# Conditioned low-rank layers, then shared, routed and final per-sample expert layers

A Trainium2 kernel in raw Bass, and a series of changes to it. Each change is traced through the code, then its result is given.

The kernel folds two conditioned linear layers into one matrix and one bias per sample; PE applies the matrix to 256 tokens per sample, and ACT and DVE add the bias to give x2. It then runs 16 shared units, 32 routed units and 8 final-layer units, each made of gate and up products on PE, a GELU on ACT (a SiLU in the final layer), a gating product on DVE, a split into high and low parts, and a down product on PE. Operands of the large products are split into a rounded high part by ACT or DVE and a remainder by Pool or DVE, and the split products are accumulated in PSUM. Gate results alternate between two PSUM banks and up results rotate over four (three in the final layer), apart from the final layer's last unit, while the split hidden values rotate over four SBUF slots. Every engine issues its own instruction stream, and counted semaphores such as `up_ready`, `act_done`, `prod_done`, `h_hi_done`, `h_lo_done` and `down_done` order them.

## The inputs

The reference program's inputs, by name, type and shape:

~~~text
x: float32 [8, 256, 128]
cond_8: float32 [8, 8]
L0_cond_weight: float32 [8, 128, 128]
L0_cond_mask: float32 [128, 128]
L0_cond_bias: float32 [128]
L1_cond_W_base: float32 [128, 128]
L1_cond_b_base: float32 [128]
L1_cond_As: float32 [8, 16, 128]
L1_cond_Bs: float32 [8, 128, 16]
L2_cond_skill_gate: float32 [8, 128, 512]
L2_cond_skill_up: float32 [8, 128, 512]
L2_cond_skill_down: float32 [8, 512, 128]
L2_cond_shared_gate: float32 [128, 512]
L2_cond_shared_up: float32 [128, 512]
L2_cond_shared_down: float32 [512, 128]
L3_cond_W_up: float32 [8, 256, 128]
L3_cond_b_up: float32 [8, 256]
L3_cond_W_gate: float32 [8, 256, 128]
L3_cond_b_gate: float32 [8, 256]
L3_cond_W_down: float32 [8, 128, 256]
L3_cond_b_down: float32 [8, 128]
~~~

## The kernel

This version passes the check below. Parts that the changes do not touch are left out, as marked.

~~~python
from contextlib import ExitStack
import numpy as np
import concourse.bass as bass
from concourse import mybir
F32 = mybir.dt.float32
F32R = mybir.dt.float32r
I32 = mybir.dt.int32
ALU = mybir.AluOpType
ACT = mybir.ActivationFunctionType
AX_X = mybir.AxisListType.X
P = 128
B, S, D = 8, 256, 128
E = 8
RANK = 16
LORA_SCALE = 32.0 / RANK
I_MOE = 512
H_L3 = 256
TOKENS = B * S
PAIR = 2 * S
PAIRS = B // 2
SLAB = 3 * 256
SLAB_GU = 512
WIDE = 2 * SLAB_GU + 256
RAW_AT = SLAB_GU
DOWN_AT = 2 * SLAB_GU
HALVES = I_MOE // 256
SLABS_EXPERTS = E * HALVES
SLABS_L3 = E
MOE_LAYER_SCALE = 1.0 / 12
TBLK = D // RANK
UNITS_SHARED = PAIRS * 4
UNITS_ROUTED = B * 4
PREPS = UNITS_ROUTED + B
R0 = UNITS_SHARED
T0 = UNITS_SHARED + UNITS_ROUTED
W_SLOTS = 4
H_SLOTS = 4
DOWN_LAG = 3
ACC_AT = 2
ACC_BIAS = 2
WARM_UP = (256, 256, 128)
HI_UNIT = {2: 0, 3: 1, 5: 2, 6: 3, 8: 4, 9: 5, 10: 6, 11: 7}
# ... lines 43 to 45 left out
BIAS_POOL_Q = 1
BIAS_DVE_Q = 8
POOL_SUMS = (0, 1, 2, 4)
FINISHED = (3, 5, 6, 7)
DMA = 16
C_COND = 0
C_ROW = C_COND + B * E
C_DIAG = C_ROW + B
C_RANK = C_DIAG + B * RANK
C_VECS = C_RANK + E
C_W = C_VECS + 2 + 5 * E
C_COLS = C_W + 2 * P
def build(nc, x_first, first_in, second_in, third_in, fourth_in, x_rest, slabs_moe, slabs_l3, slabs_shared, outT):
    with ExitStack() as ctx:
        def sb(name, shape, dt=F32):
            return ctx.enter_context(nc.sbuf_tensor(name, shape, dt))
        def bank(name):
            return ctx.enter_context(nc.psum_tensor(name, [P, 512], F32))
        def sem(name):
            return ctx.enter_context(nc.semaphore(name))
        slabs = sb("slabs", [P, SLABS_EXPERTS + SLABS_L3, WIDE])
        sh_raw = sb("sh_raw", [P, HALVES * SLAB])
        scratch = slabs[:, SLABS_EXPERTS + 3:, :].rearrange("p s w -> p (s w)")
        taken = [0]
        def early(*shape):
            n = int(np.prod(shape))
            at = taken[0]
            taken[0] += n
            part = scratch[:, at:at + n]
            return part if len(shape) == 1 else part.rearrange("p (a b) -> p a b", b=shape[1])
        x_res = sb("x_res", [P, TOKENS])
        cond_all = sb("cond_all", [P, C_COLS])
# ... lines 78 to 95 left out
        a_bias_y = sb("a_bias_y", [P, B])
        w0_b = early(B, P)
        r1_b = early(B, P)
        m_b = early(B, P)
        c_b = sb("c_b", [P, B])
        x_hi = sb("x_hi", [P, TOKENS], F32R)
# ... lines 102 to 114 left out
        w_sum = sb("w_sum", [P, B])
        w_norm = sb("w_norm", [P, 2, B])
        w_part = sb("w_part", [P, 2, B])
        w_rest = sb("w_rest", [P, 2, B])
        w_route = sb("w_route", [P, 2 * B])
        slab_at = sb("slab_at", [1, PREPS], I32)
        bias_prod = sb("bias_prod", [P, 5, B, E])
        bias_b = sb("bias_b", [P, 5, B])
        sh_hi = sb("sh_hi", [P, HALVES * SLAB], F32R)
        sh_lo = sb("sh_lo", [P, HALVES * SLAB], F32R)
        w_gu = sb("w_gu", [P, W_SLOTS, 2 * SLAB_GU], F32R)
        dn_hi = sb("dn_hi", [P, W_SLOTS, 256], F32R)
        dn_lo = sb("dn_lo", [P, W_SLOTS, 256], F32R)
        h_act = sb("h_act", [P, 2, 512])
        h_pair = sb("h_pair", [P, H_SLOTS, 2, 512], F32R)
        h_hi, h_lo = h_pair[:, :, 0, :], h_pair[:, :, 1, :]
        out_part = sb("out_part", [P, 2, S])
        table_first = sb("table_first", [P, 2])
        gate_ps = [bank("gate0"), bank("gate1")]
        up_ps = [bank("up0"), bank("up1"), bank("up2"), bank("up3")]
        acc_ps = ctx.enter_context(nc.psum_tensor("acc", [P, 2 * 512], F32))
        l3_up = [up_ps[0], up_ps[1], up_ps[3]]
        last_gate = [gate_ps[1][:, 0:S], gate_ps[0][:, 0:S]]
        last_up = [up_ps[1][:, 0:S], acc_ps[:, 512 + S:1024]]
        m_first_banks = [up_ps[0][:, 0:P], gate_ps[0][:, 0:P]]
        m_banks = [None, gate_ps[1][:, 0:S], up_ps[1][:, 0:S], acc_ps[:, S:2 * S]]
        d_first, d_second, d_third, d_fourth, d_x, d_x_rest = (
            sem(n) for n in ("d_first", "d_second", "d_third", "d_fourth", "d_x", "d_x_rest"))
        d_expert = [sem(f"d_expert{e}") for e in range(E)]
        d_l3 = [sem(f"d_l3_{k}") for k in range(E // 2)]
        d_gu = [sem(f"d_gu{k}") for k in range(W_SLOTS)]
        moe_hi, moe_lo = sem("moe_hi"), sem("moe_lo")
        l3_hi, l3_lo = sem("l3_hi"), sem("l3_lo")
        d_shared = [sem("d_shared0"), sem("d_shared1")]
        d_out, half_added = sem("d_out"), sem("half_added")
        dve_step, zeros_ready = sem("dve_step"), sem("zeros_ready")
        scaled_ready, bias_prod_ready = sem("scaled_ready"), sem("bias_prod_ready")
        bw_ready, base_ready = sem("bw_ready"), sem("base_ready")
        pool_step = sem("pool_step")
        top1_ready, top2_ready, second_ready, hit_ready, key_ready, first_ready = (
            sem(n) for n in ("top1_ready", "top2_ready", "second_ready", "hit_ready", "key_ready", "first_ready"))
        sum_ready, total_ready, scale_ready, route_ready = (
            sem(n) for n in ("sum_ready", "total_ready", "scale_ready", "route_ready"))
        w0_sum, lora_sum = sem("w0_sum"), sem("lora_sum")
        w0_ready, r1_ready = sem("w0_ready"), sem("r1_ready")
        m_sum, m_ready = sem("m_sum"), sem("m_ready")
        r1_first, m_first_sum, m_first = sem("r1_first"), sem("m_first_sum"), sem("m_first")
        a_bias_sum, a_bias_ready, c_sum = sem("a_bias_sum"), sem("a_bias_ready"), sem("c_sum")
        x2_first_sum, x2_sum, x2_ready, x2_hi_half, x2_hi, x2_lo = (
            sem(n) for n in ("x2_first_sum", "x2_sum", "x2_ready", "x2_hi_half", "x2_hi", "x2_lo"))
        shift_ready, exp_ready, table_ready = sem("shift_ready"), sem("exp_ready"), sem("table_ready")
        sh_hi_ready, sh_lo_ready = sem("sh_hi_ready"), sem("sh_lo_ready")
        gate_ready, up_ready = sem("gate_ready"), sem("up_ready")
        act_done, prod_done = sem("act_done"), sem("prod_done")
        h_hi_done, h_lo_done = sem("h_hi_done"), sem("h_lo_done")
        down_done = sem("down_done")
        acc_read = sem("acc_read")
        wd_hi_done, wd_lo_done = sem("wd_hi_done"), sem("wd_lo_done")
        biased, summed, finished = sem("biased"), sem("summed"), sem("finished")
        x3_hi, x3_lo = sem("x3_hi"), sem("x3_lo")
        block = ctx.enter_context(nc.Block())
        def acc(group, n):
            return acc_ps[:, bass.ds((group % 2) * 512, n)]
        def l3_acc(t):
            return (acc(0, S), acc(1, S), up_ps[2][:, 0:S], acc(0, S), up_ps[3][:, 0:S], gate_ps[1][:, 0:S],
                    gate_ps[0][:, 0:S], up_ps[0][:, 0:S])[t]
        def slab_of(engine, q):
            return engine.value_load(slab_at[0:1, bass.ds(q, 1)], min_val=0,
                                     max_val=(SLABS_EXPERTS + SLABS_L3 - 1) * WIDE)
        def slab_cols(at, offset, n):
            return slabs_flat[:, bass.ds(at + offset, n)]
        def hi_part(first, n):
            return slabs[:, first:first + n, 0:SLAB_GU]
        def raw_part(first, n):
            return slabs[:, first:first + n, RAW_AT:RAW_AT + SLAB_GU]
        def x2_ps(b):
            if b < 2:
                return up_ps[2 + b][:, 0:S]
            return acc_ps[:, 512 + (b % 2) * S:512 + (b % 2 + 1) * S]
        def h_of(u):
            return up_ps[u % 4][:] if u < T0 else l3_up[(u - T0) % 3][:]
        def rows(ap, b):
            return ap.unsqueeze(1).to_broadcast([P, b, ap.shape[-1]])
        slabs_flat = slabs[:].rearrange("p s w -> p (s w)")
        @block.sync
        def _(sp):
            sp.dma_start(cond_all[:, :], first_in).then_inc(d_first, DMA)
            sp.dma_start(second_sb[:, :, :], second_in).then_inc(d_second, DMA)
            sp.dma_start(third_sb[:, :, :], third_in).then_inc(d_third, DMA)
            sp.dma_start(fourth_sb[:, :, :], fourth_in).then_inc(d_fourth, DMA)
            sp.dma_start(x_res[:, 0:PAIR], x_first).then_inc(d_x, DMA)
            sp.dma_start(sh_raw[:, 0:SLAB], slabs_shared[0]).then_inc(d_shared[0], DMA)
            sp.dma_start(sh_raw[:, SLAB:], slabs_shared[1]).then_inc(d_shared[1], DMA)
            sp.dma_start(x_res[:, PAIR:], x_rest).then_inc(d_x_rest, DMA)
            for e in range(E):
                sp.dma_start(slabs[:, 2 * e:2 * e + 2, RAW_AT:], slabs_moe[:, 2 * e:2 * e + 2, :]).then_inc(d_expert[e], DMA)
            for k in range(E // 2):
                if k == 1:
                    sp.wait_ge(x2_sum, PAIRS - 1)
                first = SLABS_EXPERTS + 2 * k
                sp.dma_start(slabs[:, first:first + 2, RAW_AT:], slabs_l3[:, 2 * k:2 * k + 2, :]).then_inc(d_l3[k], DMA)
            sp.wait_ge(table_ready, 1)
            sp.wait_ge(moe_lo, E)
            for q in range(PREPS):
                if q == UNITS_ROUTED:
# ... lines 220 to 234 left out
        def _(pe):
            def mm(out, lhsT, rhs, start, stop):
                return nc.tensor.matmul(out, lhsT, rhs, start=start, stop=stop)
            def split_product(out, a_hi, a_lo, b_hi, b_lo, start=True, stop=True):
                mm(out, a_hi, b_hi, start, False)
                mm(out, a_hi, b_lo, False, False)
                return mm(out, a_lo, b_hi, False, stop)
            pe.wait_ge(zeros_ready, 1)
            for n in WARM_UP:
                mm(acc_ps[:, 0:n], zeros[:], zeros[:, 0:1].to_broadcast([P, n]), True, True)
            for k in range(TBLK):
                if k == 0:
                    pe.wait_ge(d_first, DMA)
                elif k == 2:
                    pe.wait_ge(d_second, DMA)
                elif k == 6:
                    pe.wait_ge(d_third, DMA)
                block_sum = mm(up_ps[2 + k // 4][:, (k % 4) * P:(k % 4 + 1) * P], w_l0_blocks[k], y_diag, True, True)
                if k % 4 == 3:
                    block_sum.then_inc(w0_sum, 1)
            def lora(out, first_b, n):
                mm(out, lora_a, lora_bw[:, first_b:first_b + n, :].rearrange("p b o -> p (b o)"),
                   True, True).then_inc(lora_sum, 1)
            pe.wait_ge(bw_ready, 1)
            lora(gate_ps[0][:, 0:S], 0, 2)
            pe.wait_ge(d_fourth, DMA)
            mm(acc_ps[:, 512:512 + B], lora_aT, bias_l0.to_broadcast([P, B]), True, True).then_inc(a_bias_sum, 1)
            pe.wait_ge(bw_ready, 2)
            lora(gate_ps[1][:], 2, 4)
            def first_matrix():
                pe.wait_ge(w0_ready, 2)
                for b in range(2):
                    pe.wait_ge(r1_first, b + 1)
                    mm(m_first_banks[b], w0_b[:, b, :], r1_b[:, b, :], True, True).then_inc(m_first_sum, 1)
            def matrix(p):
                pe.wait_ge(r1_ready, 2)
                pe.wait_ge(w0_ready, 4)
                if p == 3:
                    pe.wait_ge(acc_read, ACC_BIAS)
                for b in (2 * p, 2 * p + 1):
                    at = (b % 2) * P
                    last = mm(m_banks[p][:, at:at + P], w0_b[:, b, :], r1_b[:, b, :], True, True)
                last.then_inc(m_sum, 1)
            first_matrix()
            pe.wait_ge(bw_ready, 3)
            lora(up_ps[1][:, 0:S], 6, 2)
            pe.wait_ge(base_ready, 1)
            pe.wait_ge(a_bias_ready, 1)
            mm(acc_ps[:, 0:B], base_i[:], bias_l0.to_broadcast([P, B]), True, False)
            mm(acc_ps[:, 0:B], lora_bT, a_bias_y[:], False, True).then_inc(c_sum, 1)
            pe.wait_ge(d_x, DMA)
            def first_x2():
                pe.wait_ge(w0_ready, 4)
                for b in range(2):
                    pe.wait_ge(m_first, b + 1)
                    mm(x2_ps(b), m_b[:, b, :], x_res[:, b * S:(b + 1) * S], True, True).then_inc(x2_first_sum, 1)
            def x2(p):
                pe.wait_ge(m_ready, p)
# ... lines 293 to 298 left out
                for k in range(2):
                    b = 2 * p + k
                    last = mm(x2_ps(b), m_b[:, b, :],
                              x_res[:, b * S:(b + 1) * S], True, True)
                last.then_inc(x2_sum, 1)
            def gate_free(u):
                if u >= 2:
                    pe.wait_ge(act_done, u - 1 if u <= T0 + 1 else T0 + 2 * (u - 1 - T0))
            def up_free(u):
                if u in (2, 3):
                    pe.wait_ge(x2_ready, 1)
                    pe.wait_ge(x2_lo, 1)
                elif u >= T0:
                    pe.wait_ge(h_lo_done, (T0 - 3, T0 - 2, T0)[u - T0] if u < T0 + 3 else u - 2)
                elif u >= 4:
                    pe.wait_ge(h_lo_done, u - 3)
            def up_bank(u):
                return up_ps[u % 4] if u < T0 else l3_up[(u - T0) % 3]
            def shared_up(p, c):
                u = 4 * p + c
                gate_free(u)
                up_free(u)
                at = (c // 2) * SLAB + (c % 2) * P
                tok = bass.ds(p * PAIR, PAIR)
                for out, off, done in ((gate_ps[c % 2], 0, gate_ready), (up_ps[c], 256, up_ready)):
                    w = slice(at + off, at + off + P)
                    split_product(out[:], sh_hi[:, w], sh_lo[:, w], x_hi[:, tok], x_lo[:, tok]).then_inc(done, 1)
            def first_shared_up():
                pe.wait_ge(x2_hi_half, 1)
                pe.wait_ge(x2_hi, 1)
                parts = ((gate_ps[0], slice(0, P), gate_ready), (up_ps[0], slice(256, 256 + P), up_ready))
                for out, w, _ in parts:
                    mm(out[:], sh_hi[:, w], x_hi[:, 0:PAIR], True, False)
                pe.wait_ge(sh_lo_ready, 1)
                for out, w, _ in parts:
                    mm(out[:], sh_lo[:, w], x_hi[:, 0:PAIR], False, False)
                pe.wait_ge(x2_lo, 1)
                for out, w, done in parts:
                    mm(out[:], sh_hi[:, w], x_lo[:, 0:PAIR], False, True).then_inc(done, 1)
            def hidden_split(u):
                pe.wait_ge(h_hi_done, u + 1)
                pe.wait_ge(h_lo_done, u + 1)
            def acc_bank_free(group):
                pe.wait_ge(acc_read, group + 1)
            def shared_down(p, c):
# ... lines 344 to 349 left out
                if u == 4:
                    pe.wait_ge(x2_ready, PAIRS)
                    pe.wait_ge(x2_lo, PAIRS)
                at = (c // 2) * SLAB + SLAB_GU + (c % 2) * P
                w = slice(at, at + P)
                split_product(acc(p, 512), sh_hi[:, w], sh_lo[:, w], h_hi[:, c, :], h_lo[:, c, :],
                              c == 0, c == 3).then_inc(down_done, 1)
            def weights_here(q):
                pe.wait_ge(d_gu[q % W_SLOTS], (q // W_SLOTS + 1) * DMA)
            def gate_up_split(q, off):
                slot = q % W_SLOTS
                return (w_gu[:, slot, off:off + P], w_gu[:, slot, SLAB_GU + off:SLAB_GU + off + P])
            def slab_up(u, q, b):
                gate_free(u)
                up_free(u)
                weights_here(q)
                tok = slice(b * S, (b + 1) * S)
                for out, off, done in ((gate_ps[u % 2], 0, gate_ready), (up_bank(u), 256, up_ready)):
                    for c in range(2):
                        w_hi, w_lo = gate_up_split(q, off + c * P)
                        last = split_product(out[:, c * S:(c + 1) * S], w_hi, w_lo, x_hi[:, tok], x_lo[:, tok])
                    last.then_inc(done, 1)
            def slab_down(u, q, out, start, stop):
                hidden_split(u)
                pe.wait_ge(wd_hi_done, q + 1)
                pe.wait_ge(wd_lo_done, q + 1)
                for c in range(2):
                    w = slice(c * P, (c + 1) * P)
                    h = slice(c * S, (c + 1) * S)
                    last = split_product(out, dn_hi[:, q % W_SLOTS, w], dn_lo[:, q % W_SLOTS, w],
                                         h_hi[:, u % H_SLOTS, h], h_lo[:, u % H_SLOTS, h],
                                         start and c == 0, stop and c == 1)
                last.then_inc(down_done, 1)
# ... lines 383 to 390 left out
                def both(c, start, stop):
                    w, h = slice(c * P, (c + 1) * P), slice(c * S, (c + 1) * S)
                    return mm(acc(b, 512), dn_hi[:, q % W_SLOTS, w], h_pair[:, slot, :, h], start, stop)
                def low(c):
                    w, h = slice(c * P, (c + 1) * P), slice(c * S, (c + 1) * S)
                    mm(acc(b, S), dn_lo[:, q % W_SLOTS, w], h_hi[:, slot, h], False, False)
# ... lines 397 to 407 left out
            for u in range(1, UNITS_SHARED):
                p, c = u // 4, u % 4
                if p == 0:
                    pe.wait_ge(sh_hi_ready, c // 2 + 1)
                    pe.wait_ge(sh_lo_ready, c // 2 + 1)
                    pe.wait_ge(m_ready, 2)
                if c == 0:
# ... lines 415 to 427 left out
            def l3_down(t):
                if t < 2:
                    acc_bank_free(PAIRS + B + t)
                elif t == 2:
                    pe.wait_ge(h_lo_done, T0 - 1)
                elif t == 3:
                    pe.wait_ge(biased, 1)
                elif t == 4:
                    pe.wait_ge(h_lo_done, T0 + 6)
                else:
                    pe.wait_ge(act_done, T0 + 2 * (B - 1) + t - 4)
                slab_down(T0 + t, UNITS_ROUTED + t, l3_acc(t), True, True)
# ... lines 440 to 453 left out
            def last_down():
                t = B - 1
                pe.wait_ge(wd_hi_done, PREPS)
                pe.wait_ge(wd_lo_done, PREPS)
                for c in range(2):
                    pe.wait_ge(h_hi_done, T0 + t + 1 + c)
                    pe.wait_ge(h_lo_done, T0 + t + 1 + c)
                    w = slice(c * P, (c + 1) * P)
                    h = slice(c * S, (c + 1) * S)
                    last = split_product(l3_acc(t), dn_hi[:, t % 4, w], dn_lo[:, t % 4, w],
                                         h_hi[:, t % 4, h], h_lo[:, t % 4, h], c == 0, c == 1)
                last.then_inc(down_done, 1)
# ... lines 466 to 480 left out
        def _(act):
# ... lines 482 to 489 left out
            def round_shared(k):
                act.wait_ge(d_shared[k], DMA)
                at = slice(k * SLAB, (k + 1) * SLAB)
                nc.scalar.activation(sh_hi[:, at], sh_raw[:, at], ACT.Copy).then_inc(sh_hi_ready, 1)
            def round_x2(p):
                act.wait_ge(x2_sum, p)
                for b in (2 * p, 2 * p + 1):
                    last = nc.scalar.activation(x_hi[:, b * S:(b + 1) * S], x2_ps(b), ACT.Identity, bias=c_b[:, b:b + 1])
                last.then_inc(x2_hi, 1)
# ... lines 499 to 507 left out
            def gelu(u):
                act.wait_ge(gate_ready, u + 1)
                if u >= 2:
                    act.wait_ge(prod_done, u - 1)
                nc.scalar.activation(h_act[:, u % 2, :], gate_ps[u % 2][:], ACT.Gelu_apprx_tanh).then_inc(act_done, 1)
            def round_h(u):
                act.wait_ge(prod_done, u + 1)
                if u >= H_SLOTS:
                    act.wait_ge(down_done, u + 1 - H_SLOTS)
                nc.scalar.activation(h_hi[:, u % H_SLOTS, :], h_of(u), ACT.Copy).then_inc(h_hi_done, 1)
            def round_expert(e):
                act.wait_ge(d_expert[e], DMA)
                nc.scalar.activation(hi_part(2 * e, 2).bitcast(F32R), raw_part(2 * e, 2), ACT.Copy).then_inc(moe_hi, 1)
            def round_l3(e):
                act.wait_ge(d_l3[e // 2], DMA)
                first = SLABS_EXPERTS + e
                nc.scalar.activation(hi_part(first, 1).bitcast(F32R), raw_part(first, 1), ACT.Copy).then_inc(l3_hi, 1)
            def round_down(q):
                at = slab_of(act, q)
                if q >= W_SLOTS:
                    act.wait_ge(down_done, R0 + q - W_SLOTS + 1)
                nc.scalar.activation(dn_hi[:, q % W_SLOTS, :], slab_cols(at, DOWN_AT, 256),
                                     ACT.Copy).then_inc(wd_hi_done, 1)
# ... lines 531 to 545 left out
            def add_bias(t):
                act.wait_ge(down_done, T0 + t + 1)
                if POOL_SUMS.index(t) >= 2:
                    act.wait_ge(summed, POOL_SUMS.index(t) - 1)
                nc.scalar.activation(out_part[:, POOL_SUMS.index(t) % 2, :], l3_acc(t), ACT.Identity,
                                     bias=bias_b[:, 4, t:t + 1]).then_inc(biased, 1)
# ... lines 552 to 583 left out
        def _(pool):
            steps = [0]
            def then(ins):
                steps[0] += 1
                ins.then_inc(pool_step, 1)
                pool.wait_ge(pool_step, steps[0])
            def over_e(ap):
                return ap.unsqueeze(2).to_broadcast([P, B, E])
            def lo_shared(k):
                at = slice(k * SLAB, (k + 1) * SLAB)
                pool.wait_ge(d_shared[k], DMA)
                pool.wait_ge(sh_hi_ready, k + 1)
                nc.gpsimd.tensor_tensor(sh_lo[:, at], sh_raw[:, at],
                                        sh_hi[:, at].bitcast(F32), ALU.subtract).then_inc(sh_lo_ready, 1)
            pool.wait_ge(top1_ready, 1)
            nc.gpsimd.tensor_tensor(shifted[:], cond_sb, over_e(top1[:]), ALU.subtract).then_inc(shift_ready, 1)
            pool.wait_ge(d_fourth, DMA)
            nc.gpsimd.tensor_tensor(base_i[:], ident, w_baseT, ALU.add).then_inc(base_ready, 1)
            pool.wait_ge(hit_ready, 1)
            nc.gpsimd.tensor_tensor(key[:], hit[:, 1], rows(rank_e, B), ALU.mult).then_inc(key_ready, 1)
            lo_shared(0)
            pool.wait_ge(first_ready, 1)
# ... lines 606 to 610 left out
            nc.gpsimd.tensor_scalar(slab_at[0:1, UNITS_ROUTED:], first[0:1, 0], -float(WIDE),
                                    float((SLABS_EXPERTS + E) * WIDE), ALU.mult, ALU.add).then_inc(table_ready, 1)
            lo_shared(1)
            pool.wait_ge(second_ready, 1)
            pool.wait_ge(sum_ready, 1)
            then(nc.gpsimd.tensor_tensor(w_pick[:], exp_pick[:], rows(exp_sum[:], 2), ALU.mult))
            nc.gpsimd.tensor_tensor(w_sum[:], w_pick[:, 0], w_pick[:, 1], ALU.add).then_inc(total_ready, 1)
            pool.wait_ge(scale_ready, 1)
            then(nc.gpsimd.tensor_tensor(w_norm[:], w_pick[:], rows(w_sum[:], 2), ALU.mult))
            nc.gpsimd.tensor_scalar(w_part[:], w_norm[:], 1.0 - MOE_LAYER_SCALE, None, ALU.mult)
            then(nc.gpsimd.tensor_scalar(w_rest[:], w_norm[:], MOE_LAYER_SCALE, None, ALU.mult))
            nc.gpsimd.tensor_tensor(w_route[:].rearrange("p (b k) -> p k b", k=2), w_rest[:], w_part[:],
                                    ALU.add).then_inc(route_ready, 1)
            for e in range(E):
                pool.wait_ge(moe_hi, e + 1)
                nc.gpsimd.tensor_tensor(raw_part(2 * e, 2).bitcast(F32R), raw_part(2 * e, 2), hi_part(2 * e, 2),
                                        ALU.subtract).then_inc(moe_lo, 1)
            def lo_down(q):
                at = slab_of(pool, q)
                pool.wait_ge(wd_hi_done, q + 1)
                nc.gpsimd.tensor_tensor(dn_lo[:, q % W_SLOTS, :], slab_cols(at, DOWN_AT, 256),
                                        dn_hi[:, q % W_SLOTS, :].bitcast(F32), ALU.subtract).then_inc(wd_lo_done, 1)
            def lo_x3(b):
                pool.wait_ge(x3_hi, b + 1)
                at = slice(b * S, (b + 1) * S)
                nc.gpsimd.tensor_tensor(x_lo[:, at], x_res[:, at], x_hi[:, at].bitcast(F32),
                                        ALU.subtract).then_inc(x3_lo, 1)
            def lo_l3(k):
                pool.wait_ge(l3_hi, 2 * k + 2)
                first = SLABS_EXPERTS + 2 * k
                nc.gpsimd.tensor_tensor(raw_part(first, 2).bitcast(F32R), raw_part(first, 2), hi_part(first, 2),
                                        ALU.subtract).then_inc(l3_lo, 1)
            pool.wait_ge(table_ready, 1)
            for q in range(UNITS_ROUTED):
                lo_down(q)
                if q == BIAS_POOL_Q:
                    for k in range(5):
                        nc.gpsimd.tensor_tensor(bias_prod[:, k], rows(bias_l3[:, k], B), one_hot[:],
                                                ALU.mult).then_inc(bias_prod_ready, 1)
                if q in LO_L3_Q:
                    lo_l3(LO_L3_Q[q])
                if q >= 4 and q % 4 == 3:
                    lo_x3(q // 4 - 1)
            def add_residual(t):
                pool.wait_ge(biased, POOL_SUMS.index(t) + 1)
                at = slice(t * S, (t + 1) * S)
                nc.gpsimd.tensor_tensor(x_res[:, at], out_part[:, POOL_SUMS.index(t) % 2, :], x_res[:, at],
                                        ALU.add).then_inc(summed, 1)
            for q in range(UNITS_ROUTED, PREPS):
                lo_down(q)
# ... lines 661 to 666 left out
        def _(dve):
            V = nc.vector
            steps = [0]
            def then(ins):
                steps[0] += 1
                ins.then_inc(dve_step, 1)
                dve.wait_ge(dve_step, steps[0])
            def over_e(ap):
                return ap.unsqueeze(2).to_broadcast([P, B, E])
            def choose_biases():
                then(V.tensor_reduce(bias_b[:], bias_prod[:], AX_X, ALU.add))
            V.memset(zeros[:], 0.0).then_inc(zeros_ready, 1)
            V.memset(shift_pick[:, 0], 0.0).then_inc(zeros_ready, 1)
            dve.wait_ge(d_first, DMA)
            V.tensor_scalar(cond_scaled[:], cond_row, LORA_SCALE, None, ALU.mult).then_inc(scaled_ready, 1)
            V.tensor_reduce(top1[:], cond_sb, AX_X, ALU.max).then_inc(top1_ready, 1)
            dve.wait_ge(top1_ready, 1)
            then(V.tensor_tensor(hit[:, 0], cond_sb, over_e(top1[:]), ALU.is_equal))
            then(V.tensor_tensor(key[:], hit[:, 0], rows(rank_e, B), ALU.mult))
            then(V.tensor_reduce(first[:, 0], key[:], AX_X, ALU.max))
            then(V.tensor_tensor(one_hot[:], rows(rank_e, B), over_e(first[:, 0]), ALU.is_equal))
            dve.wait_ge(d_third, DMA)
            def mask_w0(k, first_b, n):
                dve.wait_ge(w0_sum, k + 1)
                kk = slice(4 * k, 4 * k + 4)
                V.tensor_tensor(
                    w0_b[:].rearrange("o b (k t) -> o k b t", t=RANK)[:, kk, first_b:first_b + n],
                    up_ps[2 + k][:].rearrange("o (k b t) -> o k b t", k=4, t=RANK)[:, :, first_b:first_b + n],
                    mask.rearrange("o (k t) -> o k t", t=RANK)[:, kk].unsqueeze(2).to_broadcast([P, 4, n, RANK]),
                    ALU.mult).then_inc(w0_ready, 1)
            mask_w0(0, 0, 2)
            dve.wait_ge(shift_ready, 1)
            then(V.scalar_tensor_tensor(rest[:], one_hot[:], -3.0e38, shifted[:], ALU.mult, ALU.add))
            V.tensor_reduce(shift_pick[:, 1], rest[:], AX_X, ALU.max).then_inc(top2_ready, 1)
            dve.wait_ge(top2_ready, 1)
            V.tensor_tensor(hit[:, 1], rest[:], over_e(shift_pick[:, 1]), ALU.is_equal).then_inc(hit_ready, 1)
            mask_w0(1, 0, 2)
            dve.wait_ge(base_ready, 1)
            def add_base(k, first_b, n, bank):
                dve.wait_ge(lora_sum, k + 1)
                V.tensor_tensor(r1_b[:, first_b:first_b + n, :], bank.rearrange("c (b o) -> c b o", b=n),
                                rows(base_i[:], n), ALU.add).then_inc(r1_ready, 1)
            def combine(k):
                dve.wait_ge(m_sum, k)
                bb = slice(2 * k, 2 * k + 2)
                V.tensor_tensor(m_b[:, bb, :], m_banks[k].rearrange("c (b o) -> c b o", b=2),
                                r1_b[:, bb, :], ALU.add).then_inc(m_ready, 1)
            dve.wait_ge(lora_sum, 1)
            for b in range(2):
                V.tensor_tensor(r1_b[:, b, :], gate_ps[0][:, b * P:(b + 1) * P], base_i[:], ALU.add).then_inc(r1_first, 1)
            dve.wait_ge(a_bias_sum, 1)
            V.tensor_tensor(a_bias_y[:], acc_ps[:, 512:512 + B], cond_scaled[:], ALU.mult).then_inc(a_bias_ready, 1)
            mask_w0(0, 2, 6)
            dve.wait_ge(r1_first, 2)
            for b in range(2):
                dve.wait_ge(m_first_sum, b + 1)
                V.tensor_tensor(m_b[:, b, :], m_first_banks[b], r1_b[:, b, :], ALU.add).then_inc(m_first, 1)
            mask_w0(1, 2, 6)
            add_base(1, 2, 4, gate_ps[1][:])
            dve.wait_ge(c_sum, 1)
            V.tensor_scalar(c_b[:], acc_ps[:, 0:B], bias_l1, None, ALU.add).then_inc(acc_read, ACC_BIAS)
            add_base(2, 6, 2, up_ps[1][:, 0:S])
            dve.wait_ge(key_ready, 1)
            V.tensor_reduce(first[:, 1], key[:], AX_X, ALU.max).then_inc(first_ready, 1)
            dve.wait_ge(acc_read, ACC_BIAS)
            dve.wait_ge(x2_first_sum, 2)
            V.tensor_scalar(x_hi[:, S:2 * S], x2_ps(1), c_b[:, 1:2], None, ALU.add).then_inc(x2_hi, 1)
            def split_x2(p):
                dve.wait_ge(x2_hi, p + 1)
                for b in (2 * p, 2 * p + 1):
                    at = slice(b * S, (b + 1) * S)
                    last = V.scalar_tensor_tensor(x_lo[:, at], x2_ps(b), c_b[:, b:b + 1], x_hi[:, at].bitcast(F32),
                                                  ALU.add, ALU.subtract)
                last.then_inc(x2_lo, 1)
            def keep_x2(p):
                for b in (2 * p, 2 * p + 1):
                    at = slice(b * S, (b + 1) * S)
                    last = V.tensor_scalar(x_res[:, at], x2_ps(b), c_b[:, b:b + 1], None, ALU.add)
                last.then_inc(x2_ready, 1)
            dve.wait_ge(x2_hi_half, 1)
            split_x2(0)
            dve.wait_ge(r1_ready, 2)
            combine(1)
            combine(2)
            keep_x2(0)
            def lo_h(u):
                dve.wait_ge(h_hi_done, u + 1)
                V.tensor_tensor(h_lo[:, u % H_SLOTS, :], h_of(u),
                                h_hi[:, u % H_SLOTS, :].bitcast(F32), ALU.subtract).then_inc(h_lo_done, 1)
            def product(u, weight=None):
                k = u % 2
                dve.wait_ge(act_done, u + 1)
                dve.wait_ge(up_ready, u + 1)
                if weight is None:
                    ins = V.tensor_tensor(h_of(u), h_act[:, k, :], h_of(u), ALU.mult)
                else:
                    ins = V.scalar_tensor_tensor(h_of(u), h_act[:, k, :], weight, h_of(u), ALU.mult, ALU.mult)
                ins.then_inc(prod_done, 1)
            def add_acc(group, n, down):
                at = slice(group * n, (group + 1) * n)
                dve.wait_ge(down_done, down)
                V.tensor_tensor(x_res[:, at], acc(group, n), x_res[:, at], ALU.add).then_inc(acc_read, 1)
            def add_halves(b, down):
                at = slice(b * S, (b + 1) * S)
                dve.wait_ge(down_done, down)
                V.tensor_tensor(x_res[:, at], acc(b, 512)[:, S:2 * S], x_res[:, at], ALU.add).then_inc(half_added, 1)
                dve.wait_ge(half_added, b + 1)
                V.tensor_tensor(x_res[:, at], acc(b, S), x_res[:, at], ALU.add).then_inc(acc_read, 1)
            def round_x3(b):
                dve.wait_ge(acc_read, ACC_BIAS + PAIRS + b + 1)
                at = slice(b * S, (b + 1) * S)
                V.tensor_copy(x_hi[:, at], x_res[:, at]).then_inc(x3_hi, 1)
            def weigh():
                dve.wait_ge(exp_ready, 1)
                then(V.tensor_reduce(exp_sum[:], expd[:], AX_X, ALU.add))
                V.reciprocal(exp_sum[:], exp_sum[:]).then_inc(sum_ready, 1)
            def normalise():
                dve.wait_ge(total_ready, 1)
                V.reciprocal(w_sum[:], w_sum[:]).then_inc(scale_ready, 1)
            weigh()
            product(0)
            combine(3)
            for u in range(1, UNITS_SHARED):
                if u == 2:
                    normalise()
# ... lines 792 to 816 left out
            def finish(t):
                dve.wait_ge(down_done, T0 + t + 1)
                at = slice(t * S, (t + 1) * S)
                V.scalar_tensor_tensor(x_res[:, at], l3_acc(t), bias_b[:, 4, t:t + 1], x_res[:, at],
                                       ALU.add, ALU.add).then_inc(finished, 1)
            for t in range(B - 1):
                u = T0 + t
                dve.wait_ge(up_ready, u + 1)
                for c in range(2):
                    dve.wait_ge(act_done, T0 + 2 * t + c + 1)
                    at = slice(c * S, (c + 1) * S)
                    last = V.scalar_tensor_tensor(h_of(u)[:, at], h_of(u)[:, at], bias_b[:, 2 + c, t:t + 1],
                                                  h_act[:, t % 2, at], ALU.add, ALU.mult)
                last.then_inc(prod_done, 1)
                lo_h(u - 1)
# ... lines 832 to 838 left out
            for c in range(2):
# ... lines 840 to 842 left out
                V.scalar_tensor_tensor(last_up[c], last_up[c], bias_b[:, 2 + c, t:t + 1],
                                       h_act[:, t % 2, at], ALU.add, ALU.mult).then_inc(prod_done, 1)
                if c == 0:
                    lo_h(u - 1)
            for c in range(2):
                dve.wait_ge(h_hi_done, u + 1 + c)
                h = slice(c * S, (c + 1) * S)
                V.tensor_tensor(h_lo[:, t % 4, h], last_up[c], h_hi[:, t % 4, h].bitcast(F32),
                                ALU.subtract).then_inc(h_lo_done, 1)
            for t in range(5, B):
                finish(t)
def cond_layout(cond, vecs, w_l0):
    p = np.arange(P)
    c = np.zeros((P, C_COLS), np.float32)
    c[:, C_COND:C_ROW] = cond.reshape(1, B * E)
    c[:, C_ROW:C_DIAG] = cond.T[p // RANK]
    diag = c[:, C_DIAG:C_RANK].reshape(P, B, RANK)
    diag[p, :, p % RANK] = cond.T[p // RANK]
    c[:, C_DIAG:C_RANK] = diag.reshape(P, B * RANK)
    c[:, C_RANK:C_VECS] = E - np.arange(E)
    c[:, C_VECS:C_W] = vecs
    c[:, C_W:] = w_l0.reshape(P, 2 * P)
    return c
def kernel(x, cond_8, L0_cond_weight, L0_cond_mask, L0_cond_bias, L1_cond_W_base, L1_cond_b_base,
# ... lines 867 to 873 left out
    def moe_slabs(gate, up, down):
        n = gate.shape[0]
        cols = [w.reshape(n, D, HALVES, 256).transpose(1, 0, 2, 3) for w in (gate, up)]
        rows = down.reshape(n, HALVES, 2, P, D).transpose(3, 0, 1, 2, 4).reshape(P, n, HALVES, 2 * D)
        return cat([*cols, rows], axis=3).reshape(P, n * HALVES, SLAB)
# ... lines 879 to 899 left out
    args = {k: nc.dram_tensor(k, v.shape, F32, kind="ExternalInput").ap() for k, v in data.items()}
    outT = nc.dram_tensor("outT", (P, TOKENS), F32, kind="ExternalOutput").ap()
# ... lines 902 to 906 left out
~~~

## The check

Each version is built for the chip and then run in the instruction-level simulator with its race detector on. The run must end, and the outputs must be finite and agree with the reference within bounds. A version can fail by a data race (a PSUM bank conflict among them), a semaphore race, a deadlock, NaN or inf, wrong values, a read of memory that it has not written, or a refusal by the build. The simulator fills memory that was never written with NaN and refuses most reads of bytes that still belong to an earlier tile.

## Change 1, to the kernel above

~~~diff
--- before.py
+++ after.py
@@ -192,6 +192,8 @@
                 return up_ps[2 + b][:, 0:S]
             return acc_ps[:, 512 + (b % 2) * S:512 + (b % 2 + 1) * S]
         def h_of(u):
+            if u < UNITS_SHARED:
+                return sh_raw[:, (u % 3) * 512:(u % 3 + 1) * 512]
             return up_ps[u % 4][:] if u < T0 else l3_up[(u - T0) % 3][:]
         def rows(ap, b):
             return ap.unsqueeze(1).to_broadcast([P, b, ap.shape[-1]])
~~~

For shared units, `h_of(u)` now returns one of three 512-column regions of `sh_raw` in place of `up_ps[u % 4]`, while `product` keeps its text. Two things are to be checked: whether every read of `sh_raw` by `round_shared` and `lo_shared` ends before `product` writes a region, and whether the operand `product` multiplies by `h_act` is the up projection that PE signalled with `up_ready`.

`SLAB` is 768, so slab 0 is columns 0 to 767 of `sh_raw` and slab 1 is 768 to 1535. Region 0 (0 to 511) lies in slab 0. Before `product(0)`, `first_shared_up` passes `pe.wait_ge(sh_lo_ready, 1)` ahead of its `up_ready` increment, so `lo_shared(0)` has ended. Region 1 is columns 512 to 1023 and reaches 256 columns into slab 1, which `lo_shared(1)` reads on Pool. `product(1)` waits for `act_done` of 2 and `up_ready` of 2. On PE, unit 1 has `c // 2 + 1` equal to 1, so its waits cover `sh_hi_ready` of 1 and `sh_lo_ready` of 1. The second `sh_lo_ready` increment is not among them, and Pool can still be reading columns 768 to 1023 when DVE writes them.

`product` still passes `h_of(u)` as its second operand. PE puts the up projection in `up_ps[c]`, but `h_of(u)` now names raw weights, so `h_act` is multiplied by the wrong tensor from unit 0 on. That fault shows when outputs are compared at the end; the unordered write by `product(1)` is met earlier, as a race on `sh_raw`.

Verdict: it fails with a data race.

Result: the version failed with a data race.

~~~text
RaceCondition: Single-core race (core 0)
WRITE(sh_raw) without proper synchronization with prior op READ(sh_raw) which is Pool instruction #15, but this WRITE is only synchronized with Pool instructions through #9.
Prior Instruction I-3077 :  PL TensorTensor wait:S[sh_hi_ready]>=2 out=[dt.float32r@sh_lo_set+768:[[1536, 128], [1, 768]]] in=[dt.float32@sh_raw_set+768:[[1536, 128], [1, 768]], dt.float32@sh_hi_set+768:[[1536, 128], [1, 768]]] op=AluOpType.subtract  update:S[sh_lo_ready]++1
Current Instruction I-3902 : DVE TensorTensor wait:S[up_ready]>=2 out=[dt.float32@sh_raw_set+512:[[1536, 128], [1, 512]]] in=[dt.float32@h_act_set+512:[[1024, 128], [1, 512]], dt.float32@sh_raw_set+512:[[1536, 128], [1, 512]]] op=AluOpType.mult  update:S[prod_done]++1
~~~

## Change 2, to the kernel above

~~~diff
--- before.py
+++ after.py
@@ -136,8 +136,7 @@
         l3_up = [up_ps[0], up_ps[1], up_ps[3]]
         last_gate = [gate_ps[1][:, 0:S], gate_ps[0][:, 0:S]]
         last_up = [up_ps[1][:, 0:S], acc_ps[:, 512 + S:1024]]
-        m_first_banks = [up_ps[0][:, 0:P], gate_ps[0][:, 0:P]]
-        m_banks = [None, gate_ps[1][:, 0:S], up_ps[1][:, 0:S], acc_ps[:, S:2 * S]]
+        m_banks = [gate_ps[0][:, 0:S], gate_ps[1][:, 0:S], up_ps[1][:, 0:S], acc_ps[:, S:2 * S]]
         d_first, d_second, d_third, d_fourth, d_x, d_x_rest = (
             sem(n) for n in ("d_first", "d_second", "d_third", "d_fourth", "d_x", "d_x_rest"))
         d_expert = [sem(f"d_expert{e}") for e in range(E)]
@@ -265,7 +264,7 @@
                 pe.wait_ge(w0_ready, 2)
                 for b in range(2):
                     pe.wait_ge(r1_first, b + 1)
-                    mm(m_first_banks[b], w0_b[:, b, :], r1_b[:, b, :], True, True).then_inc(m_first_sum, 1)
+                    mm(m_banks[0][:, b * P:(b + 1) * P], w0_b[:, b, :], r1_b[:, b, :], True, True).then_inc(m_first_sum, 1)
             def matrix(p):
                 pe.wait_ge(r1_ready, 2)
                 pe.wait_ge(w0_ready, 4)
@@ -720,7 +719,7 @@
             dve.wait_ge(r1_first, 2)
             for b in range(2):
                 dve.wait_ge(m_first_sum, b + 1)
-                V.tensor_tensor(m_b[:, b, :], m_first_banks[b], r1_b[:, b, :], ALU.add).then_inc(m_first, 1)
+                V.tensor_tensor(m_b[:, b, :], m_banks[0][:, b * P:(b + 1) * P], r1_b[:, b, :], ALU.add).then_inc(m_first, 1)
             mask_w0(1, 2, 6)
             add_base(1, 2, 4, gate_ps[1][:])
             dve.wait_ge(c_sum, 1)
~~~

The first two M products, formerly in `up_ps[0]` and `gate_ps[0]`, now go to adjacent column halves of `gate_ps[0]`, as `m_banks[0]`. Two things are to be checked: whether PE's product for `b = 0` stays clear of DVE's reads of the `lora` result in `gate_ps[0]`, and whether PE's product for `b = 1` stays clear of DVE's read of the first half for `m_b`.

`bank` allocates `[P, 512]` float32, 2048 bytes per partition, so all of `gate_ps[0]` is one PSUM bank. `lora(gate_ps[0][:, 0:S], 0, 2)` fills its first 256 columns, and DVE reads them in two adds: columns 0 to 127, then 128 to 255, each raising `r1_first` by 1. PE's product for `b = 0` waits for `w0_ready` of 2, raised by masks that precede both adds, and for `r1_first` of 1. It therefore starts once the first add is done, while the second may be reading columns 128 to 255. PE now writes columns 0 to 127 of that bank on all 128 partitions. The columns are disjoint, but the Trainium skill's PSUM page makes a collision of any two engines in one bank and quadrant at the same time, whichever bytes they touch.

For `b = 1`, PE waits for `r1_first` of 2 and not for `m_first`. DVE's read of the first half waits for `m_first_sum` of 1, not 2, so that pair is unordered in the same bank too. It comes later in both streams. The conflict in `gate_ps[0]` between PE's first product and DVE's second add is met first.

Verdict: it fails with a data race.

Result: the version failed with a data race.

~~~text
PsumBankConflict: PSUM bank conflict (core 0): PE WRITE(gate0) and the earlier DVE READ(gate0) both use PSUM bank 0, partitions 0-31, and nothing orders them: the earlier instruction is DVE instruction #15 and engine PE is only synchronized with DVE instructions through #14. Two engines may not access one 2048-byte PSUM bank within the same 32-partition quadrant at the same time, reads included and whether or not their bytes overlap (here partitions 0-127 on DVE and 0-127 on PE): the bank is one single-ported RAM per partition and the hardware does not arbitrate. On trn2 the NEFF runs to completion and NRT reports TRAINIUM_NC_ERROR_TYPE_PSUM_COLLISION (NRT_EXEC_COMPLETED_WITH_ERR, code 1004), a colliding read can return corrupted data and a colliding Activation or DVE write is mostly dropped; measured for every pairing of a PE write, an Activation read or write and a DVE read or write in one block, clean across quadrants and across banks. Order the two with a semaphore wait, or put them on different banks. (neuron-cc's scheduler fences such pairs, in a pass concourse does not run; Tile serializes the accesses to each PSUM bank.)
[cut]
~~~

## Change 3, to the kernel above

This one passes the check and is taken as given; later changes start from it.

~~~diff
--- before.py
+++ after.py
@@ -758,7 +758,11 @@
                 dve.wait_ge(act_done, u + 1)
                 dve.wait_ge(up_ready, u + 1)
                 if weight is None:
-                    ins = V.tensor_tensor(h_of(u), h_act[:, k, :], h_of(u), ALU.mult)
+                    if u < 2:
+                        dve.wait_ge(sh_lo_ready, u + 1)
+                    elif u > 2:
+                        dve.wait_ge(h_lo_done, u - 2)
+                    ins = V.tensor_tensor(h_of(u), h_act[:, k, :], up_ps[u % 4][:], ALU.mult)
                 else:
                     ins = V.scalar_tensor_tensor(h_of(u), h_act[:, k, :], weight, h_of(u), ALU.mult, ALU.mult)
                 ins.then_inc(prod_done, 1)
~~~

## Change 4, on top of change 3

~~~diff
--- before.py
+++ after.py
@@ -192,6 +192,8 @@
                 return up_ps[2 + b][:, 0:S]
             return acc_ps[:, 512 + (b % 2) * S:512 + (b % 2 + 1) * S]
         def h_of(u):
+            if u < UNITS_SHARED:
+                return sh_raw[:, (u % 3) * 512:(u % 3 + 1) * 512]
             return up_ps[u % 4][:] if u < T0 else l3_up[(u - T0) % 3][:]
         def rows(ap, b):
             return ap.unsqueeze(1).to_broadcast([P, b, ap.shape[-1]])
~~~

For shared units, `h_of(u)` now returns one of three 512-column regions of `sh_raw`, so `product` writes there while reading `up_ps[u % 4]`. Two things are to be checked: whether `round_shared` and `lo_shared` have finished with every slab a region touches before units 0, 1 and 2 write it, and whether `round_h(u - 3)` and `lo_h(u - 3)` have finished reading before `product(u)` reuses their region.

`sh_raw` has 1536 columns: slab 0 is 0 to 767, slab 1 is 768 to 1535. Region 0 lies in slab 0, region 1 (512 to 1023) touches both, region 2 (1024 to 1535) lies in slab 1. `product(0)` waits for `sh_lo_ready` of 1 and `product(1)` for 2, and `product(2)` follows on the DVE stream that has already passed 2. Each increment is the end of `lo_shared(k)`, which itself waited for `sh_hi_ready` of `k + 1`, the end of `round_shared(k)`. Both readers of each touched slab are finished before its first write.

`product(u)` with `u > 2` reuses the region of unit `u - 3` and waits for `h_lo_done` of `u - 2`, which counts `lo_h(0)` to `lo_h(u - 3)`. `lo_h(u - 3)` waits for `h_hi_done` of `u - 2`, so `round_h(u - 3)` has ended too.

The diff changes no wait, increment or issue order, so the counts are reached as in the version it starts from. `product` reads `up_ps[u % 4]`, rewritten by unit `u + 4` only after `h_lo_done` of `u + 1`, and `round_h` and `lo_h` read the region just written.

Verdict: it passes the check.

Result: the version passed the check.
